# A change to a kernel

A Trainium2 kernel in Tile for eight cores. Each change is traced through the code before it is run; then its result is given, and at the end why.

## The inputs

From the reference program:

~~~python
kernel_name = 'mk_xattn_ffn_d1_seqx_r4_db638b'
~~~

The reference program's inputs, by name, type and shape, before any split over the cores:

~~~text
x: bfloat16 [16, 256, 256]
ctx_1024: bfloat16 [16, 256, 256]
L0_xattn_igate_kernel: bfloat16 [768, 8]
L0_xattn_igate_bias: bfloat16 [8]
L0_xattn_fgate_kernel: bfloat16 [768, 8]
L0_xattn_fgate_bias: bfloat16 [8]
L0_xattn_outnorm_weight: bfloat16 [8, 32]
L0_ffn_w12: bfloat16 [8, 1024, 256]
L0_ffn_w3: bfloat16 [8, 256, 512]
L0_ffn_gate_w: bfloat16 [8, 256]
~~~

## The kernel

This version passes the check below. Lines that stand in the diff are not repeated here, as marked.

~~~python
import math
# ... lines 2 to 10 stand in the diff
ENG = mybir.EngineType
GROUPS = [list(range(8))]
MESH = ("core_a", "core_b", "hbm")
C = 64
def input_shard_spec():
    return {
        "x": (MESH, None, None),
        "ctx_1024": (MESH, None, None),
        "L0_ffn_w12": (MESH, None, None),
        "L0_ffn_w3": (MESH, None, None),
    }
def kernel(tc, ins, outs):
    nc = tc.nc
    V, S, G, T = nc.vector, nc.scalar, nc.gpsimd, nc.tensor
# ... lines 25 to 64 stand in the diff
        iota8 = cp.tile([128, 2, 8], F32, name="iota8")
# ... lines 66 to 298 stand in the diff
                V.max_index(ix[:, st], mx[:, st], sc[:, st])
            ixf = wp.tile([128, 2, 2], F32, name="ixf")
            V.tensor_copy(ixf[:], ix[:, :, 0:2])
            mk = wp.tile([128, 2, 2, 8], F32, name="mk")
            V.tensor_tensor(
                mk[:],
                iota8[:].unsqueeze(2).to_broadcast([128, 2, 2, 8]),
                ixf[:].unsqueeze(3).to_broadcast([128, 2, 2, 8]),
                ALU.is_equal,
# ... lines 308 to 322 stand in the diff
                V.tensor_tensor(
                    Gb[b][:, st],
                    iotaC[:].unsqueeze(1).to_broadcast([128, 8, C]),
# ... lines 326 to 340 stand in the diff
            V.tensor_copy(GT[b][:], gtp[:])
        def experts(b):
# ... lines 343 to 358 stand in the diff
                    h2 = psB.tile([128, 4, 2 * C], F32, name="pq")
                    for half, hp in ((0, h1), (1, h2)):
                        for ht in range(4):
                            for dt in range(2):
                                c0 = 512 * half + 128 * ht
                                T.matmul(
                                    hp[:, ht], wall[dt][:, e, c0 : c0 + 128],
                                    xg[:, dt, p, 2 * j : 2 * j + 2].rearrange("p a c -> p (a c)"),
                                    start=(dt == 0), stop=(dt == 1),
                                )
                    sl = wp.tile([128, 4, 2 * C], BF, name="sl")
                    S.activation(sl[:], h1[:], ACT.Silu)
                    hid = wp.tile([128, 4, 2 * C], BF, name="hid")
                    V.tensor_tensor(hid[:], sl[:], h2[:], ALU.mult)
                    for ht in range(4):
                        T.matmul(yp[:, j], hid[:, ht], wall[2][:, e, 256 * ht : 256 * ht + 256], start=(ht == 0), stop=(ht == 3))
                Y = wp.tile([128, 2, 256], BF, name="Y")
                S.copy(Y[0:64], yp[0:64])
                V.tensor_copy(Y[64:128, 1], yp[64:128, 0])
                V.tensor_copy(Y[64:128, 0], yp[64:128, 1])
                for st in range(2):
# ... lines 380 to 399 stand in the diff
~~~

## The check

Each version is built for the chip and then run in the instruction-level simulator with its race detector on. The run must end, and the outputs must be finite and agree with the reference within bounds. A version can fail by a data race, a semaphore race, a deadlock, NaN or inf, wrong values, a read of memory that it has not written, or a refusal by the build. The simulator fills memory that was never written with NaN and refuses most reads of bytes that still belong to an earlier tile. Tile gives a tile its slot at its first write; tiles of one tag take their slots in the order in which the code first writes them, while other ready work may be reordered; a deadlock over slots is found when the kernel is built.

## Change 1, to the kernel above

~~~diff
--- before.py
+++ after.py
@@ -2,9 +2,11 @@
 import concourse.bass as bass
 import concourse.tile as tile
 from concourse import mybir
+from concourse.libnrt import PhysicalAddress, get_dma_mask_from_physical, logical_to_physical_core_id
 BF = mybir.dt.bfloat16
 F32 = mybir.dt.float32
 U32 = mybir.dt.uint32
+I32 = mybir.dt.int32
 ALU = mybir.AluOpType
 ACT = mybir.ActivationFunctionType
 AX = mybir.AxisListType
@@ -25,40 +27,39 @@
     out = outs[0]
     x, ctx = ins["x"], ins["ctx_1024"]
     pre = "L0_xattn_"
+    HL = 0.5 * math.log(32.0)
     with (
         tc.sbuf_pool(name="const", bufs=1) as cp,
         tc.sbuf_pool(name="work", bufs=2) as wp,
         tc.psum_pool(name="psA", bufs=2) as psA,
         tc.psum_pool(name="psB", bufs=2) as psB,
-        tc.psum_pool(name="psH", bufs=2) as psH,
-        tc.psum_pool(name="psM", bufs=2) as psM,
+        tc.psum_pool(name="psH", bufs=1) as psH,
+        tc.psum_pool(name="psM", bufs=1) as psM,
     ):
         x_sb = cp.tile([128, 4, 256], BF, name="x_sb")
         c_sb = cp.tile([128, 4, 256], BF, name="c_sb")
-        xv = x[:, :, :].rearrange("b (s p) d -> p (b s) d", p=128)
-        cv = ctx[:, :, :].rearrange("b (s p) d -> p (b s) d", p=128)
-        nc.sync.dma_start(out=x_sb[:], in_=xv)
-        nc.scalar.dma_start(out=c_sb[:], in_=cv)
         wraw = cp.tile([128, 2, 6, 8], BF, name="wraw")
+        w12_sb = cp.tile([128, 8, 256], BF, name="w12_sb")
+        w3_sb = cp.tile([128, 2, 512], BF, name="w3_sb")
+        braw = cp.tile([48, 1], BF, name="braw")
+        ow_sb = cp.tile([128, 256], BF, name="ow_sb")
+        gw_sb = cp.tile([8, 256], BF, name="gw_sb")
+        nc.sync.dma_start(out=x_sb[:], in_=x[:, :, :].rearrange("b (s p) d -> p (b s) d", p=128))
+        nc.scalar.dma_start(out=c_sb[:], in_=ctx[:, :, :].rearrange("b (s p) d -> p (b s) d", p=128))
         nc.sync.dma_start(out=wraw[:, 0], in_=ins[pre + "fgate_kernel"][:, :].rearrange("(k p) n -> p k n", p=128))
         nc.sync.dma_start(out=wraw[:, 1], in_=ins[pre + "igate_kernel"][:, :].rearrange("(k p) n -> p k n", p=128))
-        w12_sb = cp.tile([128, 8, 256], BF, name="w12_sb")
-        w3_sb = cp.tile([128, 2, 512], BF, name="w3_sb")
-        nc.sync.dma_start(out=w12_sb[:], in_=ins["L0_ffn_w12"][0, :, :].rearrange("(j p) d -> p j d", p=128))
-        nc.sync.dma_start(out=w3_sb[:], in_=ins["L0_ffn_w3"][0, :, :].rearrange("(j p) d -> p j d", p=128))
-        braw = cp.tile([48, 1], BF, name="braw")
         G.memset(braw[:], 0.0)
         for b in range(2):
             for r0, nm in ((0, "fgate_bias"), (32, "igate_bias")):
-                nc.sync.dma_start(
+                nc.scalar.dma_start(
                     out=braw[r0 + 8 * b : r0 + 8 * b + 8, 0:1], in_=ins[pre + nm][:].rearrange("(n o) -> n o", o=1)
                 )
-        ow_sb = cp.tile([128, 256], BF, name="ow_sb")
+        nc.sync.dma_start(out=w12_sb[:], in_=ins["L0_ffn_w12"][0, :, :].rearrange("(j p) d -> p j d", p=128))
+        nc.sync.dma_start(out=w3_sb[:], in_=ins["L0_ffn_w3"][0, :, :].rearrange("(j p) d -> p j d", p=128))
+        nc.sync.dma_start(out=gw_sb[:], in_=ins["L0_ffn_gate_w"][:, :])
         nc.sync.dma_start(
             out=ow_sb[:], in_=ins[pre + "outnorm_weight"][:, :].rearrange("h d -> (h d)").partition_broadcast(128)
         )
-        gw_sb = cp.tile([8, 256], BF, name="gw_sb")
-        nc.sync.dma_start(out=gw_sb[:], in_=ins["L0_ffn_gate_w"][:, :])
         S.preload_act_table_set("natural_log_exp_and_others")
         dif = cp.tile([128, 128], F32, name="dif")
         iotaC = cp.tile([128, C], BF, name="iotaC")
@@ -66,233 +67,291 @@
         d16 = cp.tile([128, 16], F32, name="d16")
         ident = cp.tile([128, 128], BF, name="ident")
         identf = cp.tile([128, 128], F32, name="identf")
-        neg = cp.tile([128, 2, 128], BF, name="neg")
+        neg = cp.tile([128, 4, 128], BF, name="neg")
         tri = cp.tile([128, 128], BF, name="tri")
-        sel16 = cp.tile([80, 16], F32, name="sel16")
-        sel = cp.tile([80, 16, 128], BF, name="sel")
-        m3 = cp.tile([80, 256], BF, name="m3")
+        cen = cp.tile([128, 128], BF, name="cen")
+        sel16 = cp.tile([48, 16], F32, name="sel16")
+        sel = cp.tile([48, 16, 128], BF, name="sel")
+        m2 = cp.tile([48, 256], BF, name="m2")
         wz = cp.tile([128, 2, 6, 48], BF, name="wz")
         bias = cp.tile([48, 1], F32, name="bias")
+        v1 = cp.tile([128, 4, 8, 33], BF, name="v1")
+        cTm = [cp.tile([128, 4, 2, 256], BF, name=f"cTm{b}") for b in range(2)]
+        sb_ = [cp.tile([128, 2, 4, 33], BF, name=f"sb{b}") for b in range(2)]
         G.iota(dif[:], [[1, 128]], base=0, channel_multiplier=-1, allow_small_or_imprecise_dtypes=True)
+        G.iota(d16[:], [[1, 16]], base=0, channel_multiplier=-1, allow_small_or_imprecise_dtypes=True)
         G.memset(wz[:], 0.0)
+        G.memset(cen[:], 0.0)
+        for k in range(4):
+            G.memset(cen[32 * k : 32 * k + 32, 32 * k : 32 * k + 32], -1.0 / 32.0)
+        G.tensor_tensor(cen[:], cen[:], ident[:], ALU.add)
+        G.memset(v1[:, :, :, 32:33], 1.0)
         for b in range(2):
             for g in range(2):
                 c0 = 32 * g + 8 * b
                 G.tensor_copy(wz[:, b, :, c0 : c0 + 8], wraw[:, g])
-        G.iota(d16[:], [[1, 16]], base=0, channel_multiplier=-1, allow_small_or_imprecise_dtypes=True)
+        G.memset(m2[:], 0.0)
+        st6 = cp.tile([128, 4, 6], F32, name="st6")
+        mv = cp.tile([128, 4, 2], F32, name="mv")
+        lnv = cp.tile([128, 4], F32, name="lnv")
+        rs = cp.tile([128, 4], F32, name="rs")
+        q_sb = cp.tile([128, 4, 256], BF, name="q_sb")
+        cT = [cp.tile([128, 2, 256], BF, name=f"cT{b}") for b in range(2)]
+        qT = [cp.tile([128, 2, 256], BF, name=f"qT{b}") for b in range(2)]
+        wT = [cp.tile([128, 1024], BF, name=f"wT{k}") for k in range(3)]
+        wall = [cp.tile([128, 8, 1024], BF, name=f"wall{k}") for k in range(3)]
+        af = cp.tile([16, 256], F32, name="af")
+        mf = cp.tile([16, 256], F32, name="mf")
+        ef = cp.tile([16, 256], F32, name="ef")
+        lf = cp.tile([16, 256], F32, name="lf")
+        cs = cp.tile([16, 256], F32, name="cs")
+        av = cp.tile([16, 256], F32, name="av")
+        mm = cp.tile([16, 256], F32, name="mm")
+        rr = cp.tile([16, 4, 128], F32, name="rr")
+        aT = cp.tile([128, 2, 16], F32, name="aT")
+        wf = cp.tile([128, 4, 16], F32, name="wf")
+        def transp(ps, src, b):
+            for dt in range(2):
+                for st in range(2):
+                    T.transpose(ps[:, dt, 128 * st : 128 * st + 128], src[:, 2 * b + st, 128 * dt : 128 * dt + 128], ident[:])
+        def masked_keys(b):
+            for k in range(4):
+                G.tensor_copy(cTm[b][32 * k : 32 * k + 32, k], cT[b][32 * k : 32 * k + 32])
+        with tc.manual_schedule(engines={ENG.DVE, ENG.PE, ENG.Activation}):
+            V.tensor_scalar(ident[:], dif[:], 0.0, None, ALU.is_equal)
+            V.memset(cTm[0][:], 0.0)
+            for i in range(4):
+                V.bn_stats(st6[:, i], x_sb[:, i])
+            for i in range(4):
+                V.bn_aggr(mv[:, i], st6[:, i])
+            S.activation(lnv[:], mv[:, :, 1], ACT.Ln, bias=1e-5)
+            S.activation(rs[:], lnv[:], ACT.Exp, scale=-0.5)
+            V.tensor_scalar(identf[:], dif[:], 0.0, None, ALU.is_equal)
+            V.tensor_scalar(sel16[:], d16[0:48], 0.0, None, ALU.is_equal)
+            V.scalar_tensor_tensor(sel16[:], d16[0:48], -32.0, sel16[:], ALU.is_equal, ALU.add)
+            pc = [psA.tile([128, 2, 256], BF, name="pm") for _ in range(2)]
+            for b in range(2):
+                transp(pc[b], c_sb, b)
+            for b in range(2):
+                S.copy(cT[b][:], pc[b][:])
+            for i in range(4):
+                V.tensor_scalar(q_sb[:, i], x_sb[:, i], mv[:, i, 0:1], rs[:, i : i + 1], ALU.subtract, ALU.mult)
+            gp = psM.tile([48, 256], F32, name="yp")
+            n = 0
+            for b in range(2):
+                for k in range(2, 6):
+                    T.matmul(gp[:], wz[:, b, k], cT[b][:, k % 2], start=(n == 0), stop=False)
+                    n += 1
+            vp = psH.tile([128, 4, 256], F32, name="H")
+            for i in range(4):
+                for dt in range(2):
+                    T.matmul(
+                        vp[:, i, 128 * dt : 128 * dt + 128],
+                        cT[i // 2][:, dt, 128 * (i % 2) : 128 * (i % 2) + 128],
+                        cen[:], start=True, stop=True,
+                    )
+            pq_ = [psB.tile([128, 2, 256], BF, name="pq") for _ in range(2)]
+            for b in range(2):
+                transp(pq_[b], q_sb, b)
+            V.tensor_scalar(sel[:], sel16[:].unsqueeze(2).to_broadcast([48, 16, 128]), -1.0, None, ALU.mult)
+            S.copy(qT[0][:], pq_[0][:])
+            V.tensor_copy(qT[1][:], pq_[1][:])
+            pw = psM.tile([128, 1024], BF, name="rt")
+            for j in range(8):
+                T.transpose(pw[:, 128 * j : 128 * j + 128], w12_sb[:, j, 0:128], ident[:])
+            for b in range(2):
+                for k in range(2):
+                    T.matmul(gp[:], wz[:, b, k], qT[b][:, k], start=False, stop=(n == 11))
+                    n += 1
+            V.tensor_copy(bias[:], braw[:])
+            V.tensor_copy(wT[0][:], pw[:])
+            S.activation(af[:], gp[0:16], ACT.Abs, bias=bias[0:16])
+            V.tensor_scalar(mf[:], gp[0:16], bias[0:16], 0.0, ALU.add, ALU.min)
+            S.activation(ef[:], af[:], ACT.Exp, scale=-1.0)
+            S.activation(lf[:], ef[:], ACT.Ln, bias=1.0)
+            pw1 = psM.tile([128, 1024], BF, name="rt")
+            for j in range(8):
+                T.transpose(pw1[:, 128 * j : 128 * j + 128], w12_sb[:, j, 128:256], ident[:])
+            V.tensor_copy(wT[1][:], pw1[:])
+            V.tensor_tensor_scan(cs[:], mf[:], lf[:], 0.0, ALU.add, ALU.subtract)
+            V.scalar_tensor_tensor(av[:], gp[32:48], bias[32:48], cs[:], ALU.add, ALU.subtract)
+            V.tensor_tensor_scan(mm[:], av[:], av[:], -3.0e38, ALU.max, ALU.max)
+            for j in range(2):
+                S.copy(v1[:, 2 * j : 2 * j + 2, :, 0:32], vp[:, 2 * j : 2 * j + 2].rearrange("p i (h d) -> p i h d", h=8))
+            pw2 = psM.tile([128, 1024], BF, name="rt")
+            for ht in range(4):
+                for j in range(2):
+                    T.transpose(pw2[:, 256 * ht + 128 * j : 256 * ht + 128 * j + 128], w3_sb[:, j, 128 * ht : 128 * ht + 128], ident[:])
+            S.copy(wT[2][:], pw2[:])
+            V.tensor_copy(m2[0:16], mm[:])
+            V.tensor_tensor(m2[32:48], mm[:], m2[0:16], ALU.subtract)
+            M0 = mm[:, 127:128]
+            V.tensor_scalar(rr[:, 0], av[:, 0:128], M0, HL, ALU.subtract, ALU.subtract)
+            V.tensor_scalar(rr[:, 1], mm[:, 128:256], -1.0, M0, ALU.mult, ALU.add)
+            V.scalar_tensor_tensor(rr[:, 2:4].rearrange("p a c -> p (a c)"), mm[:], -1.0, cs[:], ALU.mult, ALU.subtract)
+            tps = psM.tile([128, 6, 16], F32, name="yp")
+            for st in range(2):
+                T.transpose(tps[:, st], av[:, 128 * st : 128 * st + 128], identf[0:16, 0:16])
+            for st in range(4):
+                T.transpose(tps[:, 2 + st], rr[:, st], identf[0:16, 0:16])
+            V.tensor_scalar(aT[:], tps[:, 0:2], -HL, None, ALU.add)
+            S.activation(wf[:], tps[:, 2:6], ACT.Exp)
+            V.tensor_scalar(wf[:, 2:4], wf[:, 2:4], 4e12, None, ALU.min)
+        for k in range(4):
+            G.tensor_scalar(neg[:, k], dif[:], 0.0, -1e30, ALU.is_lt, ALU.mult)
+        masked_keys(0)
+        G.memset(cTm[1][:], 0.0)
+        with tc.collective(replica_groups=GROUPS, shared_outs=[w[:] for w in wall], sems=3) as cc:
+            for k in range(3):
+                inc = cc.remote_dma_broadcast_einops(wall[k][:], wT[k][:], remote_sem=cc.sems[k], repeat="R p f -> S p R f")
+                cc.wait_inc(cc.sems[k], inc, acquire=[wall[k][:]])
+        masked_keys(1)
+        for b in range(2):
+            G.memset(sb_[b][:], 0.0)
+        G.tensor_scalar(tri[:], dif[:], 0.0, None, ALU.is_gt)
         G.iota(iotaC[:], [[1, C]], base=-256, channel_multiplier=0, allow_small_or_imprecise_dtypes=True)
         G.iota(iota8[:, 0], [[1, 8]], base=0, channel_multiplier=0, allow_small_or_imprecise_dtypes=True)
         G.iota(
             iota8[:, 1].rearrange("p (a j) -> p a j", j=2), [[2, 4], [-1, 2]], base=1, channel_multiplier=0,
             allow_small_or_imprecise_dtypes=True,
         )
-        G.memset(m3[:], 0.0)
-        cTm = [cp.tile([128, 4, 2, 256], BF, name=f"cTm{b}") for b in range(2)]
-        for b in range(2):
-            G.memset(cTm[b][:], 0.0)
-        st6 = cp.tile([128, 4, 6], F32, name="st6")
-        mv = cp.tile([128, 4, 2], F32, name="mv")
-        lnv = cp.tile([128, 4], F32, name="lnv")
-        rs = cp.tile([128, 4], F32, name="rs")
-        q_sb = cp.tile([128, 4, 256], BF, name="q_sb")
-        csum = cp.tile([128, 32], F32, name="csum")
-        v1 = cp.tile([128, 4, 8, 33], BF, name="v1")
-        cT = [cp.tile([128, 2, 256], BF, name=f"cT{b}") for b in range(2)]
-        qT = [cp.tile([128, 2, 256], BF, name=f"qT{b}") for b in range(2)]
-        wT = [cp.tile([128, 1024], BF, name=f"wT{k}") for k in range(3)]
-        wall = [cp.tile([128, 8, 1024], BF, name=f"wall{k}") for k in range(3)]
-        def transp(ps, src, b):
-            for dt in range(2):
-                for st in range(2):
-                    T.transpose(ps[:, dt, 128 * st : 128 * st + 128], src[:, 2 * b + st, 128 * dt : 128 * dt + 128], ident[:])
-        with tc.manual_schedule(engines={ENG.DVE, ENG.PE, ENG.Activation}):
-            V.tensor_scalar(ident[:], dif[:], 0.0, None, ALU.is_equal)
-            V.tensor_scalar(identf[:], dif[:], 0.0, None, ALU.is_equal)
-            for i in range(4):
-                V.bn_stats(st6[:, i], x_sb[:, i])
-            for i in range(4):
-                V.bn_aggr(mv[:, i], st6[:, i])
-            S.activation(lnv[:], mv[:, :, 1], ACT.Ln, bias=1e-5)
-            S.activation(rs[:], lnv[:], ACT.Exp, scale=-0.5)
-            pc = [psA.tile([128, 2, 256], BF, name="pm") for _ in range(2)]
-            for b in range(2):
-                transp(pc[b], c_sb, b)
-            for b in range(2):
-                S.copy(cT[b][:], pc[b][:])
-            V.tensor_copy(bias[:], braw[:])
-            for i in range(4):
-                V.tensor_scalar(q_sb[:, i], x_sb[:, i], mv[:, i, 0:1], rs[:, i : i + 1], ALU.subtract, ALU.mult)
-            gp = psH.tile([48, 256], F32, name="H")
-            n = 0
-            for b in range(2):
-                for k in range(2, 6):
-                    T.matmul(gp[:], wz[:, b, k], cT[b][:, k % 2], start=(n == 0), stop=False)
-                    n += 1
-            pq_ = [psB.tile([128, 2, 256], BF, name="pq") for _ in range(2)]
-            for b in range(2):
-                transp(pq_[b], q_sb, b)
-            S.copy(qT[0][:], pq_[0][:])
-            V.tensor_copy(qT[1][:], pq_[1][:])
-            for b in range(2):
-                for k in range(2):
-                    T.matmul(gp[:], wz[:, b, k], qT[b][:, k], start=False, stop=(n == 11))
-                    n += 1
-            pw = psM.tile([128, 1024], BF, name="tp")
-            for j in range(8):
-                T.transpose(pw[:, 128 * j : 128 * j + 128], w12_sb[:, j, 0:128], ident[:])
-            V.tensor_copy(wT[0][:], pw[:])
-            pw = psM.tile([128, 1024], BF, name="tp")
-            for j in range(8):
-                T.transpose(pw[:, 128 * j : 128 * j + 128], w12_sb[:, j, 128:256], ident[:])
-            V.tensor_copy(wT[1][:], pw[:])
-            pw = psM.tile([128, 1024], BF, name="tp")
-            for ht in range(4):
-                for j in range(2):
-                    T.transpose(pw[:, 256 * ht + 128 * j : 256 * ht + 128 * j + 128], w3_sb[:, j, 128 * ht : 128 * ht + 128], ident[:])
-            V.tensor_scalar(sel16[:], d16[0:80], 0.0, None, ALU.is_equal)
-            for k in (32.0, 64.0):
-                V.scalar_tensor_tensor(sel16[:], d16[0:80], -k, sel16[:], ALU.is_equal, ALU.add)
-            V.tensor_scalar(sel[:], sel16[:].unsqueeze(2).to_broadcast([80, 16, 128]), -1.0, None, ALU.mult)
-            af = cp.tile([16, 256], F32, name="af")
-            mf = cp.tile([16, 256], F32, name="mf")
-            ef = cp.tile([16, 256], F32, name="ef")
-            lf = cp.tile([16, 256], F32, name="lf")
-            cs = cp.tile([16, 256], F32, name="cs")
-            av = cp.tile([16, 256], F32, name="av")
-            mm = cp.tile([16, 256], F32, name="mm")
-            r1 = cp.tile([16, 256], F32, name="r1")
-            mc = cp.tile([16, 256], F32, name="mc")
-            S.activation(af[:], gp[0:16], ACT.Abs, bias=bias[0:16])
-            V.tensor_scalar(mf[:], gp[0:16], bias[0:16], 0.0, ALU.add, ALU.min)
-            S.activation(ef[:], af[:], ACT.Exp, scale=-1.0)
-            S.activation(lf[:], ef[:], ACT.Ln, bias=1.0)
-            V.tensor_tensor_scan(cs[:], mf[:], lf[:], 0.0, ALU.add, ALU.subtract)
-            V.scalar_tensor_tensor(av[:], gp[32:48], bias[32:48], cs[:], ALU.add, ALU.subtract)
-            V.tensor_tensor_scan(mm[:], av[:], av[:], -3.0e38, ALU.max, ALU.max)
-            V.tensor_copy(m3[0:16], mm[:])
-            V.tensor_tensor(r1[:], mm[:], m3[0:16], ALU.subtract)
-            V.tensor_copy(m3[32:48], r1[:])
-            V.tensor_tensor(m3[64:80], r1[:], m3[32:48], ALU.subtract)
-            V.tensor_tensor(mc[:], mm[:], cs[:], ALU.add)
-            tps = psH.tile([128, 2, 2, 16], F32, name="H")
-            for st in range(2):
-                T.transpose(tps[:, 0, st], av[:, 128 * st : 128 * st + 128], identf[0:16, 0:16])
-            for st in range(2):
-                T.transpose(tps[:, 1, st], mc[:, 128 * st : 128 * st + 128], identf[0:16, 0:16])
-            aT = cp.tile([128, 2, 16], F32, name="aT")
-            V.tensor_scalar(aT[:], tps[:, 0], -0.5 * math.log(32.0), None, ALU.add)
-            nx = cp.tile([128, 2, 16], F32, name="nx")
-            S.activation(nx[:], tps[:, 1], ACT.Exp, scale=-1.0)
-            for k in range(2):
-                V.tensor_scalar(neg[:, k], dif[:], 0.0, -1e30, ALU.is_lt, ALU.mult)
-            V.tensor_copy(wT[2][:], pw[:])
-            V.tensor_reduce(csum[:], c_sb[:].rearrange("p i (h d) -> p (i h) d", h=8), AX.X, ALU.add)
-            V.tensor_scalar(csum[:], csum[:], 1.0 / 32.0, None, ALU.mult)
-            V.tensor_scalar(tri[:], dif[:], 0.0, None, ALU.is_gt)
-        for b in range(2):
-            for k in range(4):
-                G.tensor_copy(cTm[b][32 * k : 32 * k + 32, k], cT[b][32 * k : 32 * k + 32])
-        G.memset(v1[:, :, :, 32:33], 1.0)
-        G.tensor_tensor(
-            v1[:].rearrange("p i h d -> p (i h) d")[:, :, 0:32],
-            c_sb[:].rearrange("p i (h d) -> p (i h) d", h=8),
-            csum[:].unsqueeze(2).to_broadcast([128, 32, 32]),
-            ALU.subtract,
-        )
-        with tc.collective(replica_groups=GROUPS, shared_outs=[w[:] for w in wall], sems=3) as cc:
-            for k in range(3):
-                inc = cc.remote_dma_broadcast_einops(wall[k][:], wT[k][:], remote_sem=cc.sems[k], repeat="R p f -> S p R f")
-                cc.wait_inc(cc.sems[k], inc, acquire=[wall[k][:]])
-        gsum = cp.tile([8, 1], F32, name="gsum")
-        V.tensor_reduce(gsum[:], gw_sb[:], AX.X, ALU.add)
-        gwc = cp.tile([8, 256], F32, name="gwc")
-        V.scalar_tensor_tensor(gwc[:], gsum[:].to_broadcast([8, 256]), -1.0 / 256.0, gw_sb[:], ALU.mult, ALU.add)
-        gps2 = psM.tile([128, 2, 8], F32, name="tp")
-        for dt in range(2):
-            T.transpose(gps2[:, dt], gwc[:, 128 * dt : 128 * dt + 128], identf[0:8, 0:8])
-        gwT = cp.tile([128, 2, 8], F32, name="gwT")
-        V.tensor_copy(gwT[:], gps2[:])
         x1 = cp.tile([128, 4, 256], F32, name="x1")
         xln = cp.tile([128, 4, 256], BF, name="xln")
+        gwT = cp.tile([128, 2, 8], F32, name="gwT")
         Gb = [cp.tile([128, 2, 8, C], BF, name=f"Gb{b}") for b in range(2)]
         Gw = [cp.tile([128, 2, 8, C], BF, name=f"Gw{b}") for b in range(2)]
         GT = [cp.tile([128, 2, 4, 128], BF, name=f"GT{b}") for b in range(2)]
+        def rsqrt_dve(name, v, shape):
+            y = wp.tile(shape, F32, name=name + "y")
+            t = wp.tile(shape, F32, name=name + "t")
+            yi = y[:].bitcast(I32)
+            V.tensor_scalar(yi, v[:].bitcast(I32), 1, None, ALU.logical_shift_right)
+            V.tensor_scalar(yi, yi, -1.0, float(0x5F3759DF), ALU.mult, ALU.add)
+            for _ in range(3):
+                V.tensor_tensor(t[:], y[:], y[:], ALU.mult)
+                V.scalar_tensor_tensor(t[:], t[:], -0.5, v[:], ALU.mult, ALU.mult)
+                V.scalar_tensor_tensor(y[:], t[:], 1.5, y[:], ALU.add, ALU.mult)
+            return y
+        def state(b):
+            v1s = wp.tile([128, 8, 33], BF, name="v1s")
+            V.tensor_tensor(v1s[:], v1[:, 2 * b], wf[:, 0, 8 * b : 8 * b + 8].unsqueeze(2).to_broadcast([128, 8, 33]), ALU.mult)
+            sp = psM.tile([128, 2, 4, 33], F32, name="yp")
+            for dt in range(2):
+                T.matmul(sp[:, dt], c_sb[:, 2 * b, 128 * dt : 128 * dt + 128], v1s[:, 4 * dt : 4 * dt + 4], start=True, stop=True)
+            for k in range(4):
+                r = slice(32 * k, 32 * k + 32)
+                if k % 2:
+                    S.copy(sb_[b][r, :, k], sp[r, :, k])
+                else:
+                    V.tensor_copy(sb_[b][r, :, k], sp[r, :, k])
+            hp = psM.tile([128, 8, 33], F32, name="yp")
+            for dt in range(2):
+                T.matmul(hp[:, 4 * dt : 4 * dt + 4], qT[b][:, dt, 128:256], sb_[b][:, dt], start=True, stop=True)
+            hs = wp.tile([128, 8, 33], BF, name="hs")
+            V.tensor_tensor(hs[:], hp[:], wf[:, 1, 8 * b : 8 * b + 8].unsqueeze(2).to_broadcast([128, 8, 33]), ALU.mult)
+            return hs
         def attention(b):
-            H = [psH.tile([128, 8, 64], F32, name="H") for _ in range(2)]
-            for h in range(8):
-                bh = 8 * b + h
-                pm = psA.tile([128, 384], F32, name="pm")
-                T.matmul(pm[:, 0:256], sel[:, bh], m3[:], start=True, stop=False, skip_group_check=True)
-                T.matmul(pm[:, 256:384], sel[:, bh], m3[:, 128:256], start=False, stop=False, skip_group_check=True)
-                pmv = pm[:].rearrange("p (a c) -> p a c", a=3)[:, 0:3:2, :]
-                T.matmul(pmv, ident[:], neg[:], start=False, stop=True, skip_group_check=True)
-                pq = psB.tile([128, 384], F32, name="pq")
-                k = h // 4
-                T.matmul(pq[:, 0:256], cTm[b][:, h % 4, k, 0:128], qT[b][:, k, :], start=True, stop=True)
-                T.matmul(pq[:, 256:384], cTm[b][:, h % 4, k, 128:256], qT[b][:, k, 128:256], start=True, stop=True)
-                D = wp.tile([128, 384], BF, name="D")
-                S.activation(D[:, 0:256], pm[:, 0:256], ACT.Exp, bias=aT[:, 0, bh : bh + 1])
-                S.activation(D[:, 256:384], pm[:, 256:384], ACT.Exp, bias=aT[:, 1, bh : bh + 1])
-                Cm = wp.tile([128, 384], BF, name="Cm")
+            H = psH.tile([128, 2, 8, 64], F32, name="H")
+            hs = None
+            for p in range(4):
+                pm = psA.tile([128, 2, 256], F32, name="pm")
+                pq = psB.tile([128, 2, 256], F32, name="pq")
+                D = wp.tile([128, 2, 256], BF, name="D")
+                Cm = wp.tile([128, 2, 256], BF, name="Cm")
+                for j in range(2):
+                    T.matmul(pm[:, j], sel[:, 8 * b + 2 * p + j], m2[:], start=(j == 0), stop=False, skip_group_check=True)
+                T.matmul(pm[:].rearrange("p j c -> p (j c)"), ident[:], neg[:], start=False, stop=True, skip_group_check=True)
+                for j in range(2):
+                    h = 2 * p + j
+                    for t in range(2):
+                        sl = slice(128 * t, 128 * t + 128)
+                        T.matmul(pq[:, j, sl], cTm[b][:, h % 4, h // 4, sl], qT[b][:, h // 4, sl], start=True, stop=True)
+                for t in range(2):
+                    for j in range(2):
+                        bh = 8 * b + 2 * p + j
+                        sl = slice(128 * t, 128 * t + 128)
+                        S.activation(D[:, j, sl], pm[:, j, sl], ACT.Exp, bias=aT[:, t, bh : bh + 1])
                 V.tensor_tensor(Cm[:], D[:], pq[:], ALU.mult)
-                T.matmul(H[0][:, h, 0:33], Cm[:, 0:128], v1[:, 2 * b, h], start=True, stop=True)
-                T.matmul(H[1][:, h, 0:33], Cm[:, 128:256], v1[:, 2 * b, h], start=True, stop=False)
-                T.matmul(H[1][:, h, 0:33], Cm[:, 256:384], v1[:, 2 * b + 1, h], start=False, stop=True)
+                for t in range(2):
+                    for j in range(2):
+                        h = 2 * p + j
+                        T.matmul(
+                            H[:, t, h, 0:33], Cm[:, j, 128 * t : 128 * t + 128], v1[:, 2 * b + t, h],
+                            start=(h == 0), stop=(t == 0), skip_group_check=True,
+                        )
+                if p == 0:
+                    hs = state(b)
+            T.matmul(H[:, 1, :, 0:33], ident[:], hs[:], start=False, stop=True, skip_group_check=True)
             n = wp.tile([128, 2, 8], F32, name="n")
             ssq = wp.tile([128, 2, 8], F32, name="ssq")
             hw = wp.tile([128, 2, 8, 32], F32, name="hw")
             sq = wp.tile([128, 2, 8, 32], F32, name="sq")
-            for st in range(2):
-                S.activation(sq[:, st], H[st][:, :, 0:32], ACT.Square)
-                V.scalar_tensor_tensor(n[:, st], H[st][:, :, 32], -1.0, nx[:, st, 8 * b : 8 * b + 8], ALU.mult, ALU.max)
-                V.tensor_tensor(n[:, st], n[:, st], H[st][:, :, 32], ALU.max)
-                V.tensor_tensor(hw[:, st], H[st][:, :, 0:32], ow_sb[:].rearrange("p (h d) -> p h d", h=8), ALU.mult)
+            S.activation(sq[:], H[:, :, :, 0:32], ACT.Square)
+            V.scalar_tensor_tensor(n[:], H[:, :, :, 32], -1.0, wf[:, 2:4, 8 * b : 8 * b + 8], ALU.mult, ALU.max)
+            V.tensor_tensor(n[:], n[:], H[:, :, :, 32], ALU.max)
+            V.tensor_scalar(n[:], n[:], 1e-6, 1e-3, ALU.add, ALU.mult)
+            V.tensor_tensor(n[:], n[:], n[:], ALU.mult)
             V.tensor_reduce(ssq[:], sq[:], AX.X, ALU.add)
-            V.tensor_scalar(n[:], n[:], 1e-6, 4e12, ALU.add, ALU.min)
-            n2 = wp.tile([128, 2, 8], F32, name="n2")
-            V.scalar_tensor_tensor(n2[:], n[:], 1e-6, n[:], ALU.mult, ALU.mult)
             vr = wp.tile([128, 2, 8], F32, name="vr")
-            V.scalar_tensor_tensor(vr[:], ssq[:], 1.0 / 32.0, n2[:], ALU.mult, ALU.add)
+            V.scalar_tensor_tensor(vr[:], ssq[:], 1.0 / 32.0, n[:], ALU.mult, ALU.add)
+            V.tensor_tensor(
+                hw[:], H[:, :, :, 0:32],
+                ow_sb[:].rearrange("p (h d) -> p h d", h=8).unsqueeze(1).to_broadcast([128, 2, 8, 32]), ALU.mult,
+            )
             lv = wp.tile([128, 2, 8], F32, name="lv")
+            rh = wp.tile([128, 2, 8], F32, name="rh")
             S.activation(lv[:], vr[:], ACT.Ln)
-            rh = wp.tile([128, 2, 8], F32, name="rh")
             S.activation(rh[:], lv[:], ACT.Exp, scale=-0.5)
-            t = wp.tile([128, 2, 256], F32, name="t")
-            V.tensor_tensor(
-                t[:].rearrange("p s (h d) -> p (s h) d", h=8),
-                hw[:].rearrange("p s h d -> p (s h) d"),
-                rh[:].rearrange("p s h -> p (s h)").unsqueeze(2).to_broadcast([128, 16, 32]),
-                ALU.mult,
-            )
-            V.tensor_tensor(x1[:, 2 * b : 2 * b + 2], t[:], x_sb[:, 2 * b : 2 * b + 2], ALU.add)
+            t_ = wp.tile([128, 2, 256], F32, name="t")
+            for st in range(2):
+                i = 2 * b + st
+                V.tensor_tensor(
+                    t_[:, st].rearrange("p (h d) -> p h d", h=8), hw[:, st],
+                    rh[:, st].unsqueeze(2).to_broadcast([128, 8, 32]), ALU.mult,
+                )
+                V.tensor_tensor(x1[:, i], t_[:, st], x_sb[:, i], ALU.add)
+        def router_weights():
+            gsum = cp.tile([8, 1], F32, name="gsum")
+            V.tensor_reduce(gsum[:], gw_sb[:], AX.X, ALU.add)
+            gwc = cp.tile([8, 256], F32, name="gwc")
+            V.scalar_tensor_tensor(gwc[:], gsum[:].to_broadcast([8, 256]), -1.0 / 256.0, gw_sb[:], ALU.mult, ALU.add)
+            gps2 = psM.tile([128, 2, 8], F32, name="rt")
+            for dt in range(2):
+                T.transpose(gps2[:, dt], gwc[:, 128 * dt : 128 * dt + 128], identf[0:8, 0:8])
+            V.tensor_copy(gwT[:], gps2[:])
         def router(b):
             xb = x1[:, 2 * b : 2 * b + 2]
-            xps = psM.tile([128, 2, 2, 128], F32, name="tp")
+            xps = psM.tile([128, 2, 2, 128], F32, name="rt")
             for st in range(2):
                 for dt in range(2):
                     T.transpose(xps[:, st, dt], xb[:, st, 128 * dt : 128 * dt + 128], identf[:])
+            xT = wp.tile([128, 2, 2, 128], F32, name="xT")
+            S.copy(xT[:], xps[:])
+            sps = psM.tile([128, 2, 8], F32, name="rt")
+            for st in range(2):
+                for dt in range(2):
+                    T.matmul(sps[:, st], xT[:, st, dt], gwT[:, dt], start=(dt == 0), stop=(dt == 1))
             s6 = wp.tile([128, 2, 6], F32, name="s6")
             mv2 = wp.tile([128, 2, 2], F32, name="mv2")
             for st in range(2):
                 V.bn_stats(s6[:, st], xb[:, st])
             for st in range(2):
                 V.bn_aggr(mv2[:, st], s6[:, st])
-            lv2 = wp.tile([128, 2], F32, name="lv2")
-            S.activation(lv2[:], mv2[:, :, 1], ACT.Ln, bias=1e-5)
-            rs2 = wp.tile([128, 2], F32, name="rs2")
-            S.activation(rs2[:], lv2[:], ACT.Exp, scale=-0.5)
-            xT = wp.tile([128, 2, 2, 128], F32, name="xT")
-            S.copy(xT[:], xps[:])
+            if b == 0:
+                lv2 = wp.tile([128, 2], F32, name="lv2")
+                S.activation(lv2[:], mv2[:, :, 1], ACT.Ln, bias=1e-5)
+                rs2 = wp.tile([128, 2], F32, name="rs2")
+                S.activation(rs2[:], lv2[:], ACT.Exp, scale=-0.5)
+            else:
+                ve = wp.tile([128, 2], F32, name="ve")
+                V.tensor_scalar(ve[:], mv2[:, :, 1], 1e-5, None, ALU.add)
+                rs2 = rsqrt_dve("rs2", ve, [128, 2])
             for st in range(2):
                 V.tensor_scalar(xln[:, 2 * b + st], xb[:, st], mv2[:, st, 0:1], rs2[:, st : st + 1], ALU.subtract, ALU.mult)
-            sps = psM.tile([128, 2, 8], F32, name="tp")
-            for st in range(2):
-                for dt in range(2):
-                    T.matmul(sps[:, st], xT[:, st, dt], gwT[:, dt], start=(dt == 0), stop=(dt == 1))
-            sc = wp.tile([128, 2, 8], F32, name="sc")
-            V.tensor_tensor(sc[:], sps[:], rs2[:].unsqueeze(2).to_broadcast([128, 2, 8]), ALU.mult)
             mx = wp.tile([128, 2, 8], F32, name="mx")
             ix = wp.tile([128, 2, 8], U32, name="ix")
+            sc = wp.tile([128, 2, 8], F32, name="sc")
+            V.tensor_copy(sc[:], sps[:])
             for st in range(2):
                 V.max(mx[:, st], sc[:, st])
             for st in range(2):
@@ -308,15 +367,20 @@
             )
             msk = wp.tile([128, 2, 8], BF, name="msk")
             V.tensor_tensor(msk[:], mk[:, :, 0], mk[:, :, 1], ALU.add)
-            pps = psM.tile([128, 2, 8], F32, name="tp")
+            pps = psM.tile([128, 2, 8], F32, name="rt")
             T.matmul(pps[:], tri[:], msk[:], start=True, stop=True)
             dd = wp.tile([128, 2], F32, name="dd")
             V.tensor_tensor(dd[:], mx[:, :, 1], mx[:, :, 0], ALU.subtract)
-            ee = wp.tile([128, 2], F32, name="ee")
-            S.activation(ee[:], dd[:], ACT.Exp)
+            V.tensor_tensor(dd[:], dd[:], rs2[:], ALU.mult)
             pp = wp.tile([128, 2, 2], F32, name="pp")
-            dn = wp.tile([128, 2], F32, name="dn")
-            V.tensor_scalar(dn[:], ee[:], 1.0, None, ALU.add)
+            if b == 0:
+                ee = wp.tile([128, 2], F32, name="ee")
+                S.activation(ee[:], dd[:], ACT.Exp)
+                dn = wp.tile([128, 2], F32, name="dn")
+                V.tensor_scalar(dn[:], ee[:], 1.0, None, ALU.add)
+            else:
+                th = wp.tile([128, 2], F32, name="th")
+                S.activation(th[:], dd[:], ACT.Tanh, scale=0.5)
             posm = wp.tile([128, 2, 8], F32, name="posm")
             V.scalar_tensor_tensor(posm[:], msk[:], -256.0, pps[:], ALU.mult, ALU.add)
             for st in range(2):
@@ -326,15 +390,19 @@
                     posm[:, st].unsqueeze(2).to_broadcast([128, 8, C]),
                     ALU.is_equal,
                 )
-            V.reciprocal(pp[:, :, 0], dn[:])
-            V.tensor_tensor(pp[:, :, 1], ee[:], pp[:, :, 0], ALU.mult)
+            if b == 0:
+                V.reciprocal(pp[:, :, 0], dn[:])
+                V.tensor_tensor(pp[:, :, 1], ee[:], pp[:, :, 0], ALU.mult)
+            else:
+                V.tensor_scalar(pp[:, :, 0], th[:], -0.5, 0.5, ALU.mult, ALU.add)
+                V.tensor_scalar(pp[:, :, 1], th[:], 0.5, 0.5, ALU.mult, ALU.add)
             tk = wp.tile([128, 2, 2, 8], F32, name="tk")
             V.tensor_tensor(tk[:], mk[:], pp[:].unsqueeze(3).to_broadcast([128, 2, 2, 8]), ALU.mult)
             tw = wp.tile([128, 2, 8], BF, name="tw")
             V.tensor_tensor(tw[:], tk[:, :, 0], tk[:, :, 1], ALU.add)
             for st in range(2):
                 G.tensor_tensor(Gw[b][:, st], Gb[b][:, st], tw[:, st].unsqueeze(2).to_broadcast([128, 8, C]), ALU.mult)
-            gtp = psM.tile([128, 2, 4, 128], BF, name="tp")
+            gtp = psM.tile([128, 2, 4, 128], BF, name="rt")
             for st in range(2):
                 for p in range(4):
                     T.transpose(gtp[:, st, p], Gw[b][:, st, 2 * p : 2 * p + 2].rearrange("p e c -> p (e c)"), ident[:])
@@ -343,16 +411,16 @@
             xg = wp.tile([128, 2, 4, 4, C], BF, name="xg")
             for st in range(2):
                 for dt in range(2):
-                    ps = psM.tile([128, 4, 2, C], F32, name="tp")
+                    ps = (psA if dt == 0 else psB).tile([128, 4, 2, C], F32, name="pm" if dt == 0 else "pq")
                     T.matmul(ps[:], xln[:, 2 * b + st, 128 * dt : 128 * dt + 128], Gb[b][:, st], start=True, stop=True)
                     if st == 0:
                         S.copy(xg[:, dt, :, 0:4:3], ps[:])
                     else:
-                        S.copy(xg[:, dt, :, 2], ps[:, :, 0])
-                        S.copy(xg[:, dt, :, 1], ps[:, :, 1])
-            acc = psH.tile([128, 2, 256], F32, name="H")
+                        V.tensor_copy(xg[:, dt, :, 2], ps[:, :, 0])
+                        V.tensor_copy(xg[:, dt, :, 1], ps[:, :, 1])
+            acc = accs[:, b]
             for p in range(4):
-                yp = psM.tile([128, 2, 256], F32, name="tp")
+                yp = psM.tile([128, 2, 256], F32, name="yp")
                 for j in range(2):
                     e = 2 * p + j
                     h1 = psA.tile([128, 4, 2 * C], F32, name="pm")
@@ -380,20 +448,37 @@
                     T.matmul(
                         acc[:, st], GT[b][:, st, p], Y[:, st], start=(p == 0 and st == 0), stop=(p == 3), skip_group_check=True
                     )
-            V.tensor_tensor(o_sb[:, 2 * b : 2 * b + 2], x1[:, 2 * b : 2 * b + 2], acc[:], ALU.add)
-        o_sb = cp.tile([128, 4, 256], BF, name="o_sb")
+            V.tensor_tensor(o_sb[b][:], x1[:, 2 * b : 2 * b + 2], acc[:], ALU.add)
+        o_sb = [cp.tile([128, 2, 256], BF, name=f"o_sb{b}") for b in range(2)]
+        oall = [cp.tile([128, 8, 512], BF, name=f"oall{b}") for b in range(2)]
+        pid = nc.sync.partition_id()
+        def send(b):
+            phys = lambda lg, arm: logical_to_physical_core_id(lg, arm.node_id_4, trn_type="TRN2")
+            with tc.collective(replica_groups=GROUPS, shared_outs=[oall[b][:]], sems=1) as cc:
+                for arm in tc.SwitchCoreId([ENG.Pool], n=256):
+                    rank = arm.logical % 8
+                    first = arm.logical - rank
+                    dst = phys(first, arm)
+                    pa = PhysicalAddress.from_phys(dst)
+                    cc.remote_dma(
+                        oall[b][:, rank], o_sb[b][:].rearrange("p i d -> p (i d)"),
+                        remote_sem=cc.sems[0], pid=pa.pnc, routing_id=pa.rid,
+                        dma_engine_mask=get_dma_mask_from_physical(arm.pa.phys, dst),
+                    )
+                    if rank == 0:
+                        inc = sum(bin(get_dma_mask_from_physical(phys(first + r, arm), dst)).count("1") for r in range(8))
+                        cc.wait_inc(cc.sems[0], inc, acquire=[oall[b][:]])
+            ov = out[:, :, :].rearrange("(r b) (s p) d -> p r b s d", b=2, p=128)
+            with tc.If(pid == 0):
+                for r in range(8):
+                    nc.sync.dma_start(out=ov[:, r, b], in_=oall[b][:, r].rearrange("p (i d) -> p i d", i=2))
+        router_weights()
         attention(0)
         router(0)
         attention(1)
         router(1)
+        accs = psH.tile([128, 2, 2, 256], F32, name="H")
         experts(0)
+        send(0)
         experts(1)
-        oall = cp.tile([128, 8, 1024], BF, name="oall")
-        with tc.collective(replica_groups=GROUPS, shared_outs=[oall[:]], sems=1) as cc:
-            o_flat = o_sb[:].rearrange("p i d -> p (i d)")
-            inc = cc.remote_dma_broadcast_einops(oall[:], o_flat, remote_sem=cc.sems[0], repeat="R p f -> S p R f")
-            cc.wait_inc(cc.sems[0], inc, acquire=[oall[:]])
-        ov = out[:, :, :].rearrange("(r b) (s p) d -> p r (b s) d", b=2, p=128)
-        for r in range(8):
-            eng = nc.sync if r % 2 == 0 else nc.scalar
-            eng.dma_start(out=ov[:, r], in_=oall[:, r].rearrange("p (i d) -> p i d", i=4))
+        send(1)
~~~

### Trace

**Step 1. Hunks in order.**
- Imports and `I32`: new names only.
- Pools: `psH` and `psM` go to `bufs=1`. The input tiles are grouped, and the DMAs move between queues.
- Constants: `neg` widens to `[128,4,128]`, `cen` is new, `sel16`, `sel` and `m2` shrink to 48 rows, and `v1`, `cTm`, `sb_` are hoisted.
- Gpsimd prologue: `cen` is built from memsets and `ident`, and `v1[..., 32:33]` and `m2` are set.
- Manual schedule: reordered. `vp` (tag `H`) and `gp`, `tps` (tag `yp`) take new places, and `pw`, `pw1`, `pw2` use tag `rt`.
- After it: `masked_keys`, the weight collective, `sb_`, `tri` and the iotas.
- New `rsqrt_dve` and `state`. `attention` goes by head pairs, with one `H` tile of 4096 bytes.
- `router`: Tanh and integer rsqrt on `b == 1`, with scores left unscaled.
- `experts`: gather PSUM moves to `pm`/`pq`, and `acc` is a slice of `accs`.
- Output: `send(b)` to core 0, with a DMA out under `tc.If(pid == 0)`.

**Step 2. PSUM space.** `pm` is 2x256x4 = 2048 bytes, so `psA` holds 2 banks, and `psB` likewise. Tag `H` has `vp` (4x256x4 = 4096), `H` (2x8x64x4 = 4096) and `accs` (4096): 2 banks with one buffer. `psM` has tags `yp` and `rt`, one bank each. The `rt` tile `[128,1024]` in bf16 is 2048 bytes. The total is 2+2+2+2 = 8 banks, which fits exactly.

**Step 3. Slots in the manual schedule.** Does a one-buffer tag lock the in-order engines? `yp`: `gp` is last read by `V.scalar_tensor_tensor(av[:], gp[32:48], ...)`, and `tps` is written by transposes of `av`, so after that read. `rt`: `pw` is read by `V.tensor_copy(wT[0][:], pw[:])`, which precedes the `af` and `mf` work, and its transposes precede the last `gp` matmuls on PE. `pw1` waits for that copy. `pw2` waits for the `wT[1]` copy, which needs only `pw1`. `vp` is drained by the `v1` copies on Activation before `wT[2]`. No wait points back, so no cycle is seen here.

**Step 4. The gpsimd prologue.** Each operand needs a writer.
- `G.iota(dif[:]...)` and `G.iota(d16[:]...)` write without reading.
- `G.memset(cen[:], 0.0)`, then for k = 0, 1, 3 the blocks `[0:32,0:32]`, `[32:64,32:64]`, `[96:128,96:128]` get -1/32.
- `G.tensor_tensor(cen[:], cen[:], ident[:], ALU.add)` reads `cen`, written just above, and `ident`.

Who writes `ident` before this line? The tile is made by `ident = cp.tile([128, 128], BF, name="ident")`, which writes nothing. The DMAs fill `x_sb`, `c_sb`, `wraw`, `braw`, `w12_sb`, `w3_sb`, `gw_sb` and `ow_sb`. The memsets touch `braw`, `wz` and `cen`. The only writer is `V.tensor_scalar(ident[:], dif[:], 0.0, None, ALU.is_equal)`, the first line inside `with tc.manual_schedule(...)`, printed well after the add.

**Step 5. Could scheduling rescue it?** Dependencies are taken from the order in which instructions are traced. The add is traced first, so the later DVE write of `ident` is a write after read: it waits for the gpsimd add. No read-after-write edge from the DVE write to the add exists. Reordering of ready work therefore cannot put the write ahead. Pool `const` has `bufs=1` and the tag is `ident` alone, so no earlier tile of that tag left data. The region `with ... as cp` up to this line is shown in full by the diff and the kernel listing, so no hidden line writes it. The add reads 128x128 bf16 elements that nothing has written; the simulator holds NaN there, and the tile has not even had its first write, at which it gets a slot.

**Step 6. What would follow.** `cen` would be NaN, and `T.matmul(vp[:, i, ...], cT[i // 2]..., cen[:], ...)` would carry it to `vp`, `v1`, `H` and the outputs. The read itself comes before any of these.

**Step 7. Accumulation in `H`.** `start=(h == 0)` is issued for t = 0 and t = 1. `H[:, t]` is 8x64x4 = 2048 bytes, one bank each, so each start clears only its own bank, as the Trainium skill's PSUM page gives the zero region. At h = 1 the columns 64:97 have clear bits and are overwritten. The final `T.matmul(H[:, 1, :, 0:33], ident[:], hs[:], start=False, ...)` adds once to all eight heads. In `pm`, `start=(j == 0)` followed by j = 1 is the same pattern, and `neg` then adds over all 512 columns. These are sound.

**Step 8. Algebra of the block state.** `rr[:, 0]` is av - M0 - HL, `rr[:, 1]` is M0 - mm for the second half, so the product of weights is exp(av - mm - HL), matching `aT` and `sel` with -1. `sb_` holds the diagonal head blocks after its zeroing, which is printed before `attention` runs. `wf[:, 2:4]` is exp(-mm - cs), as `nx` was. `cen`, were `ident` valid, would give I - 1/32 per head, with values exact in bf16.

**Step 9. Other new operands.** `masked_keys(0)` reads `cT[0]`, written by `S.copy(cT[b][:], pc[b][:])` earlier, and `cTm[0]` is zeroed by DVE first. `sel16` rows 0:48 come from `d16[0:48]`. `m2` is zeroed before `m2[0:16]` and `m2[32:48]` are filled. `rr` and `aT` are declared before use. Gpsimd gets no PSUM operand in the new lines. `router_weights` writes `gwT` before `router`.

**Step 10. Output path.** `oall[b]` is waited on only for rank 0 and then read under `pid == 0`. Whether the check wants every core's `out` is not visible in the printed lines; it does not come first in any case.

**Step 11. Weighing.** One fault is certain on every schedule: the gpsimd add reads `ident` before its only writer, and the traced order keeps it so. It is at the head of the kernel, before any NaN can reach PSUM or an output. The build might object to a tile read before its first write, and NaN would be the consequence if the read were let through; the most direct name is a read of memory never written. The forecast is a failure of that kind.

Verdict before the run: it reads memory that it has not written, or goes out of bounds (chance of passing: 4 in 100).

### Result

The version read memory that it had not written, or went out of bounds.

~~~text
concourse.bass_interp.WorkerFailure: Worker process crashed during simulation: 1 (exit code 1), 2 (exit code 1), 3 (exit code 1), 4 (exit code 1), 5 (exit code 1), 6 (exit code 1), 7 (exit code 1), 8 (exit code 1)
Worker 1 raised RuntimeError: Attempt to read data for sbuf tensor ident_138 (id: 18) accessed memory that's uninitialized
(The other workers' errors are in this exception's `raised`, and on stderr.)
~~~

## Trying a fix

Steps 4 and 5 found this: `ident_138` in the message is the tile `ident`, read by the `cen` add. A repair must trace its writer after `G.iota(dif[:]...)` and before that add; moving the one DVE line keeps `cen` ready for the `vp` matmuls.

~~~diff
--- before.py
+++ after.py
@@ -82,4 +82,5 @@
         G.iota(d16[:], [[1, 16]], base=0, channel_multiplier=-1, allow_small_or_imprecise_dtypes=True)
         G.memset(wz[:], 0.0)
+        V.tensor_scalar(ident[:], dif[:], 0.0, None, ALU.is_equal)
         G.memset(cen[:], 0.0)
         for k in range(4):
@@ -119,5 +120,4 @@
                 G.tensor_copy(cTm[b][32 * k : 32 * k + 32, k], cT[b][32 * k : 32 * k + 32])
         with tc.manual_schedule(engines={ENG.DVE, ENG.PE, ENG.Activation}):
-            V.tensor_scalar(ident[:], dif[:], 0.0, None, ALU.is_equal)
             V.memset(cTm[0][:], 0.0)
             for i in range(4):
~~~

The add now has a read-after-write edge from the DVE write, which itself needs only `dif`, so every byte of `ident` is written first and no cycle between DVE and Pool arises. No tile or buffer count changes. The remaining risk is a second fault that the crash hid: the counts and routing in `send`, the `If` on `pid`, or the integer steps of `rsqrt_dve`. The slots and PSUM total hold, so a pass is likelier than not. Chance of passing: 77 in 100.

The patched version failed with a semaphore race.

~~~text
concourse.bass_interp.WorkerRaceCondition: Worker process crashed during simulation: 1 (exit code 1)
Worker 1 raised bass_rust.SemaphoreRace: core 5 (I-1558) increments semaphore 255:monotonic_255 from 32 to 34 and is ordered neither after Pool (I-1013)'s wait for it >= 32 nor after core 6 (I-1006) (incremented it to 18), core 5 (I-1006) (incremented it to 20), core 3 (I-1006) (incremented it to 22), core 1 (I-1006) (incremented it to 24), core 0 (I-1006) (incremented it to 26), core 7 (I-1006) (incremented it to 28), core 4 (I-1006) (incremented it to 30), core 2 (I-1006) (incremented it to 32), which that wait counted: on hardware it may land first and be what that wait saw instead.
~~~

### A second try, on top of the first

The run shows the `ident` fault gone and a second one, which it hid. The increments by I-1006, from all eight cores at 2 each, take the semaphore from 16 to 32, and Pool's I-1013 waits for that. These are likely the ready signals of `send(0)`, with I-1558 that of `send(1)`; the message names no source line. Core 5 has then seen the signals sent to itself, not those sent to core 0. The weight broadcast gives a return message from every core, but `send` pushes to core 0 alone, so nothing from core 0 orders core 5's next signal after I-1013. Calling such a gather to core 0 twice in a row sets this off. A repair can order the second round or remove it: one collective over both `oall` tiles, with two semaphores, needs one round and keeps the gather to core 0.

~~~diff
--- before.py
+++ after.py
@@ -453,7 +453,7 @@
         oall = [cp.tile([128, 8, 512], BF, name=f"oall{b}") for b in range(2)]
         pid = nc.sync.partition_id()
-        def send(b):
+        def send():
             phys = lambda lg, arm: logical_to_physical_core_id(lg, arm.node_id_4, trn_type="TRN2")
-            with tc.collective(replica_groups=GROUPS, shared_outs=[oall[b][:]], sems=1) as cc:
+            with tc.collective(replica_groups=GROUPS, shared_outs=[o[:] for o in oall], sems=2) as cc:
                 for arm in tc.SwitchCoreId([ENG.Pool], n=256):
                     rank = arm.logical % 8
@@ -461,16 +461,18 @@
                     dst = phys(first, arm)
                     pa = PhysicalAddress.from_phys(dst)
-                    cc.remote_dma(
-                        oall[b][:, rank], o_sb[b][:].rearrange("p i d -> p (i d)"),
-                        remote_sem=cc.sems[0], pid=pa.pnc, routing_id=pa.rid,
-                        dma_engine_mask=get_dma_mask_from_physical(arm.pa.phys, dst),
-                    )
-                    if rank == 0:
-                        inc = sum(bin(get_dma_mask_from_physical(phys(first + r, arm), dst)).count("1") for r in range(8))
-                        cc.wait_inc(cc.sems[0], inc, acquire=[oall[b][:]])
+                    for b in range(2):
+                        cc.remote_dma(
+                            oall[b][:, rank], o_sb[b][:].rearrange("p i d -> p (i d)"),
+                            remote_sem=cc.sems[b], pid=pa.pnc, routing_id=pa.rid,
+                            dma_engine_mask=get_dma_mask_from_physical(arm.pa.phys, dst),
+                        )
+                        if rank == 0:
+                            inc = sum(bin(get_dma_mask_from_physical(phys(first + r, arm), dst)).count("1") for r in range(8))
+                            cc.wait_inc(cc.sems[b], inc, acquire=[oall[b][:]])
             ov = out[:, :, :].rearrange("(r b) (s p) d -> p r b s d", b=2, p=128)
-            with tc.If(pid == 0):
-                for r in range(8):
-                    nc.sync.dma_start(out=ov[:, r, b], in_=oall[b][:, r].rearrange("p (i d) -> p i d", i=2))
+            for b in range(2):
+                with tc.If(pid == 0):
+                    for r in range(8):
+                        nc.sync.dma_start(out=ov[:, r, b], in_=oall[b][:, r].rearrange("p (i d) -> p i d", i=2))
         router_weights()
         attention(0)
@@ -480,5 +482,4 @@
         accs = psH.tile([128, 2, 2, 256], F32, name="H")
         experts(0)
-        send(0)
         experts(1)
-        send(1)
+        send()
~~~

Only one round of ready signals follows the weight collective, so no third group can be mistaken for the second. Each half keeps its own semaphore and count, and `oall` keeps its size. The risks are two sends and two waits in one arm, the second `If`, and a first round after the weights that is still unordered against theirs. The run reached the second round without a report on the first, which favours a pass. Chance of passing: 76 in 100.

The patched version passed the check.

The pass confirms the writer of `ident` ahead of its reader, and that one collective for both halves removes the reported race. That I-1006 and I-1558 are ready signals stays likely, as does that the semaphore is core 0's, since the message names only Worker 1. No run tested the hunks apart. The second try spoke of two waits in one arm, but `cc.wait_inc` holds nothing there: it declares a count, and the later reads of `oall[b]` wait for it. The patch cures both faults rather than quieting the check, and was not run on a chip. It gives up the separate send of half 0, traced before `experts(1)`; one arm now holds both sends.

## Why change 1 failed

Two rules decide the case. The first comes from the language's dependency tracking: a read gets a read-after-write edge only from a write traced before it. Before the change no Pool line of the prologue read `ident`; its readers stood after the write, inside the manual schedule or later.

The second is the rule for a wait for at least a count. A later increment is safe if it is ordered after the wait, or after all the increments that the wait counted. Before the change there was one collective after the weights. Every core's `experts` needed weights from all eight cores, and the output went to all. Two gathers to core 0 in a row lack such a path back from core 0 between their rounds. That these rounds are ready signals is likely, not shown.

A chip would be harmed by the early read too (not run): `cen` would take whatever bytes lay in that SBUF slot and carry them through `vp` into `v1`.

The trace in hindsight. Steps 4 and 5 decided the verdict. The first result settles what step 11 left open: the build accepted the read, and the simulator refused it before any NaN travelled. Step 4 is false in one detail: it lists the -1/32 blocks for k = 0, 1, 3 only, while `for k in range(4)` also fills `[64:96,64:96]` at k = 2. Step 1 calls `sb_` hoisted, but it is new in this change. Neither slip bears on the verdict. Recounted: `vp`, `H` and `accs` are 4096 bytes each, and the PSUM total is 2+2+2+2 = 8 banks.

Step 10 left open whether every core's output is checked. The patched version still writes `out` only under `pid == 0` and passed, so the check does not need the other cores' copies. Step 3 claimed only that no cycle is seen, and no run reported a deadlock. The trace named no second fault: step 10 looked at who waits for `oall[b]`, but not at what orders `send(1)` after `send(0)` across cores, where the semaphore race lay.

To carry over. When setup code in Tile is moved earlier or a constant is newly built from another, check that each operand's writer precedes the read in code order; a later write becomes a write-after-read dependency and cannot supply the value. When one all-to-all collective becomes several sends to a single core, check also what orders each core's next increment of a receiver's semaphore after that receiver's last wait on it, or after all the increments that this wait counted. Either order is enough.
